# A change to a kernel

A Trainium2 kernel in raw Bass. Each change is traced through the code before it is run; then its result is given, and at the end why.

## The inputs

The reference program's inputs, by name, type and shape:

~~~text
x: float32 [64, 64, 256]
cond_1024: float32 [64, 256]
L0_cond_weight: float32 [512, 512]
L0_cond_bias: float32 [512]
L1_cond_gate_w: float32 [768, 4]
L1_cond_gate_b: float32 [4]
L1_cond_time_w: float32 [256, 8]
L1_cond_time_b: float32 [8]
L1_cond_ew1: float32 [4, 256, 1024]
L1_cond_eb1: float32 [4, 1024]
L1_cond_ew2: float32 [4, 1024, 256]
L1_cond_eb2: float32 [4, 256]
L1_cond_sw1: float32 [256, 1024]
L1_cond_sb1: float32 [1024]
L1_cond_sw2: float32 [1024, 256]
L1_cond_sb2: float32 [256]
~~~

## The kernel

This version passes the check below. Parts that the changes do not touch are left out, as marked.

~~~python
from contextlib import ExitStack
import concourse.bass as bass
from concourse import mybir
F32 = mybir.dt.float32
F32R = mybir.dt.float32r
BF16 = mybir.dt.bfloat16
I32 = mybir.dt.int32
ALU = mybir.AluOpType
ACT = mybir.ActivationFunctionType
AX_X = mybir.AxisListType.X
P = 128
B = 64
T = 64
D = 256
K = D // P
E = 4
HID = 1024
NCH = HID // P
GT = 8
NG = T // GT
NS = NG + 1
QT = 4
SLOTS = 8
WIDE = 12
LAST = 10
HEAD = T // 3
PROP = T - 2 * HEAD
EARLY = [0, 5, 10]
IN_RANGE = "a slot holds the number of the one batch that took it, or 0 or 1"
PHASES = [(0, 0, LAST), (1, 0, 6), (1, 6, LAST)]
LOW_LAG = 3
MAXG = (2 * B + (SLOTS - 1) * E + 3) // SLOTS
NSLOT = MAXG * WIDE
PIECE = 512
KEEP = 448
WCOLS = K * HID
RING = 3
ORDER = [E, 0, 3, 1, 2]
RUNS = [(0, 1, T, T), (0, 2, 2 * HEAD, PROP), (HEAD, 1, T, T - HEAD), (0, 1, T, T)]
TOKS = [n * length for _, n, _, length in RUNS]
MASKED_EXPERT, MASKED_STEP = 1, HEAD
PROP_AT = 2 * HEAD
assert PROP == HEAD + 1
RUN_OF = [0, 0, 3, 1, 2]
WEIGHTS_OF = [1, 1, 2, 3, 4]
LOADS = [2, None, 3, 4, None]
NQ = len(RUN_OF)
END = NQ - 1
SHORT = 5
SPLIT, SPLIT_E = 3, 2
assert RUN_OF[SPLIT] == ORDER[SPLIT_E + 1] == MASKED_EXPERT
PER = [SLOTS, SHORT, SLOTS, WIDE, LAST]
PAIR = 2 * WIDE - 1
COLS = [TOKS[e] * p - (PROP if q == SPLIT else 0) for q, (e, p) in enumerate(zip(RUN_OF, PER))]
MANY = 4096
LESS = SLOTS - SHORT
FEWEST = 3
NC, NJ = 7, 8
def over(values, n):
    return [v for v in values if v < B] + [MANY] * (n - sum(v < B for v in values))
GROUP_AT = [over([SLOTS * j - LESS * a for j in range(FEWEST + a // 3, B)], NC) for a in (1, 2, 3)]
# ... lines 62 to 64 left out
NCNT = len(GROUP_AT)
FIRST_RUN = [[-1, 1, 1, 0, 0, 0, FEWEST + 1 - LESS], [1, 0, 0, 0, 0, 0, FEWEST], [1, 0, 0, 1, 0, 0, FEWEST + 1],
             [1, 0, 0, 1, 1, 0, FEWEST + 2], [1, 0, 0, 1, 1, 1, FEWEST + 3]]
START_OF = [[0] * (NCNT + 1), *FIRST_RUN[1:4], FIRST_RUN[0], FIRST_RUN[4]]
COL_OF = [0, 4, 1, 2, 3, 5]
JUMP_AT = [[SLOTS * j for j in range(1, NJ + 1)], over([SLOTS * j for j in range(1, B)], NJ),
           over([PAIR * j for j in range(1, B)], NJ), over([LAST * j for j in range(1, B)], NJ)]
JUMP = [WIDE - SLOTS, WIDE - SLOTS, 1, WIDE - LAST]
CUT_AT = [j * PAIR + WIDE - 1 for j in range(3)]
assert CUT_AT[-1] + PAIR >= B and COLS[SPLIT] <= 512
POS_AT, LIST_AT = 2, 5
C_FIRST = [2, 3, 0, 1]
FIRST_PIECES = [0, 2, 4, 1, 3, 5, 6, 7]
PIECE_AT = {3: [0], 4: [1], 5: [2, 3], 6: [4], 7: [5], GT: [6], GT + 1: [7]}
PUT_OFF = [[], [], [], [0, 1], [2, 3], [4, 5], [6, 7], [8, 9], [10, 11], [12, 13], [14, 15], [16, 17],
           [18, 20], [19, 21], [22], [23]]
X_PARTS = [[0, 1], [2], [3], []]
X_HIGH_AT = {1: [GT, GT + 1], 2: [GT + 2, GT + 3]}
DVE_LOW = {6: 2, 7: 5, 8: SLOTS}
BOUNDS_AT = {9: (1, 2), 10: (3, 4), 11: (5,)}
C_TRI = 0
C_IOTA = C_TRI + B
C_BIDX = C_IOTA + NSLOT
C_EIGHTS = C_BIDX + 1
C_TIE = C_EIGHTS + NCNT * NC
C_CUM = C_TIE + E * E
C_JUMP = C_CUM + (NQ + 1) * (NCNT + 1)
C_BY = C_JUMP + E * NJ
C_CUT = C_BY + E
C_MASK = C_CUT + len(CUT_AT)
C_END = C_MASK + WIDE + 1
S_B1, S_B2, S_GW, S_TW, S_GB, S_TB, S_B0 = 0, 40, 50, 74, 90, 94, 102
S_END = 106
def cond_resid_kernel(nc, x, w0, w_exp, small, consts, out):
    ctx = ExitStack()
    with ctx:
        def sb(name, shape, dt=F32):
            return ctx.enter_context(nc.sbuf_tensor(name, shape, dt))
        def psum(name, shape):
            return ctx.enter_context(nc.psum_tensor(name, shape, F32))
        def sem(name):
            return ctx.enter_context(nc.semaphore(name))
# ... lines 107 to 117 left out
        pick_w = y_all[0:B, NSLOT:2 * NSLOT]
        raw_w0 = acc[:, 0, 32:64, :].rearrange("p t b -> p (t b)").rearrange("p (k n) -> p k n", n=2 * D)
        stage = sb("stage", [P, RING, PIECE])
        g_f = sb("g_f", [P, 2, 512])
        g_hi = sb("g_hi", [P, 2, 512], F32R)
        g_lo = sb("g_lo", [P, 2, 512], F32R)
        uc = sb("uc", [P, 2, K, B])
        d_t = sb("d_t", [P, K, B])
        first = sb("first", [P, S_END + 2 * K * B])
        par = first[:, 0:S_END]
        h_f = first[:, S_END:S_END + 2 * K * B].rearrange("p (i k b) -> p i k b", i=2, k=K)
        h_r = sb("h_r", [P, K, B])
        h_b = sb("h_b", [P, 3, K, B], BF16)
# ... lines 131 to 145 left out
        zy = psum("zy", [P, 3 * K, 512])
# ... lines 147 to 171 left out
        before = gs[0:B, 86:86 + E]
        cut = gs[0:B, 90:91]
        gslot2 = gs[0:B, 91:92]
        cut3 = gs[0:B, 92:92 + len(CUT_AT)]
        cmp_w = slot_w[0:B, :]
        s_first, s_wx, s_wh, s_con = (sem(n) for n in ("s_first", "s_wx", "s_wh", "s_con"))
        s_x0, s_x4, s_x1, s_x2, s_out = (sem(n) for n in ("s_x0", "s_x4", "s_x1", "s_x2", "s_out"))
        piece_in = [sem(f"piece_in{i}") for i in range(RING)]
        wx_hi, wx_split, bias_ready, warm_ready = (
            sem(n) for n in ("wx_hi", "wx_split", "bias_ready", "warm_ready"))
        opened, seeded_first, seeded_next, seeded = (sem(n) for n in ("opened", "seeded_first", "seeded_next", "seeded"))
        wh_first, wh_rest, wh_mid, wh_split = (
            sem(n) for n in ("wh_first", "wh_rest", "wh_mid", "wh_split"))
        x4_hi, x4_done = sem("x4_hi"), sem("x4_done")
        piece_hi, piece_done = sem("piece_hi"), sem("piece_done")
        raw_read, xs_hi, xa_hi, xs_done = (sem(n) for n in ("raw_read", "xs_hi", "xa_hi", "xs_done"))
        c_done, tanh_c = sem("c_done"), sem("tanh_c")
        z_done, tanh_done, d_done, q_done, h_done = (sem(n) for n in ("z_done", "tanh_done", "d_done", "q_done", "h_done"))
        h1_done, hr_done, h2_done, h3_done = (sem(n) for n in ("h1_done", "hr_done", "h2_done", "h3_done"))
        x1_sum, x1_hi, x1a_hi, x1_done, seg_done = (sem(n) for n in ("x1_sum", "x1_hi", "x1a_hi", "x1_done", "seg_done"))
        l1_done, l2_done, part_done, y_read = sem("l1_done"), sem("l2_done"), sem("part_done"), sem("y_read")
        gelu_done, ghi_done, glo_done = sem("gelu_done"), sem("ghi_done"), sem("glo_done")
        silu_t, silu_done, mod_mm = sem("silu_t"), sem("silu_done"), sem("mod_mm")
        agg_done, gate_mm, nmax_done, exp_done = sem("agg_done"), sem("gate_mm"), sem("nmax_done"), sem("exp_done")
        sel_done, pos_mm, starts_done, pick_done, list_mm, batches_done = (
            sem(n) for n in ("sel_done", "pos_mm", "starts_done", "pick_done", "list_mm", "batches_done"))
        pick_w_done, weight_mm = sem("pick_w_done"), sem("weight_mm")
        dve_math = sem("dve_math")
        gather_done, yw_done, add_done = sem("gather_done"), sem("yw_done"), sem("add_done")
        head_ready, out_ready = sem("head_ready"), sem("out_ready")
        col_done, w_ready, yw_last = sem("col_done"), sem("w_ready"), sem("yw_last")
        NP = 2 * WCOLS // PIECE
        def w_of(i):
            return w_buf[i % 2]
        def kept(part, j, n):
            return w_of(E + 1)[:, part, j * KEEP:j * KEEP + n]
        def chunk_of(j, n, keep):
            if keep:
                return kept(0, j, n), kept(1, j, n)
            return g_hi[:, j % 2, 0:n], g_lo[:, j % 2, 0:n]
        def raw_of(j, n, keep):
            if keep and j % 4 >= 2:
                return stage[:, j % 2, 0:n]
            return g_f[:, j % 2, 0:n]
        def group_bounds(eng, which=range(1, NQ + 1)):
            eng.wait_ge(starts_done, 1)
            return [eng.value_load(starts[0:1, COL_OF[q]:COL_OF[q] + 1], min_val=0, max_val=MAXG) for q in which]
        def y_bank(r):
            return [zy[:, bass.ds(((r + 1) % 2) * K + 2 + k, 1), :].rearrange("p i n -> p (i n)") for k in range(K)]
        def steps_of(q):
            if isinstance(q, int) and q in (0, NS - 1):
                return slice(0, QT) if q == 0 else slice(T - QT, T)
            return bass.ds(q * GT - QT, GT)
        def width(q):
            return (QT if isinstance(q, int) and q in (0, NS - 1) else GT) * B
        def chunk_at(g, i):
            return (g - 1, i + QT) if i < QT else (g, i - QT)
        def first_chunks(i):
            return {QT + 1: [0, 1], QT + 2: [2], QT + 3: [3]}.get(i, [])
        def piece_at(n):
            c = FIRST_PIECES[n] if n < NP else n % NP
            return slice(c * PIECE, (c + 1) * PIECE)
        def pieces_at(j):
            return [[], [0], [1], [2], [3], [4], [5], [6, 7]][j]
        def tokens_of(t, e, b):
            first, n, step, length = RUNS[e]
            v = t[..., first:first + n * length, bass.ds(b, 1)]
            if len(v.shape) == 5:
                v = v.rearrange("p s k (i t) b -> p (s k) i (t b)", i=n)
            else:
                v = v.rearrange("p k (i t) b -> p k i (t b)", i=n)
            return bass.AP(v.tensor, v.offset, [list(v.ap[0]), list(v.ap[1]), [step * B, n], [B, length]])
        def half_of(t, par, b):
            v = t[..., bass.ds(par * PROP_AT, PROP), bass.ds(b, 1)]
            if len(v.shape) == 5:
                return v.rearrange("p s k t b -> p (s k) (t b)")
            return v.rearrange("p k t b -> p k (t b)")
        def slot_cols(q, s):
            n = TOKS[RUN_OF[q]]
            return slice(s * n, COLS[q] if s == PER[q] - 1 else (s + 1) * n)
        def masked_steps(t):
            v = t[:, :, MASKED_STEP:MASKED_STEP + 1]
            return bass.AP(v.tensor, v.offset, [list(v.ap[0]), list(v.ap[1]), [TOKS[MASKED_EXPERT], WIDE]])
        block = ctx.enter_context(nc.Block())
        @block.sync
        def _(sp):
            sp.dma_start(raw_w0[:, K:2 * K], w0[:, K * 2 * D:2 * K * 2 * D].rearrange("p (k n) -> p k n", k=K)).then_inc(s_wh, 16)
            sp.dma_start(acc[:, :, 0:QT], x[:, :, 0:QT]).then_inc(s_x0, 16)
            sp.dma_start(acc[:, :, QT:GT], x[:, :, QT:GT]).then_inc(s_x4, 16)
            sp.dma_start(acc[:, :, GT:T // 2], x[:, :, GT:T // 2]).then_inc(s_x1, 16)
            for n in range(len(ORDER) * NP):
                if n == RING:
                    sp.wait_ge(wx_split, K)
                    sp.wait_ge(wh_split, K)
                    sp.wait_ge(raw_read, 1)
                    sp.dma_start(acc[:, :, T // 2:T], x[:, :, T // 2:T]).then_inc(s_x2, 16)
                    sp.dma_start(con[:], consts).then_inc(s_con, 16)
                if n >= RING:
                    sp.wait_ge(piece_done, n - RING + 1)
                sp.dma_start(stage[:, n % RING], w_exp[ORDER[n // NP], :, piece_at(n)]).then_inc(piece_in[n % RING], 16)
            sp.wait_ge(head_ready, 1)
            sp.dma_start(out[:, :, 0:HEAD], acc[:, :, 0:HEAD]).then_inc(s_out, 16)
            for k in range(K):
                sp.wait_ge(out_ready, k + 1)
                sp.dma_start(out[:, k, HEAD:T], acc[:, k, HEAD:T]).then_inc(s_out, 16)
            sp.wait_ge(s_out, 16 * (1 + K))
        @block.gpsimd
        def _(pool):
            def x_low(s):
                pool.tensor_tensor(x_hl[:, 1, :, bass.ds(s, 1), :], acc[:, :, bass.ds(s, 1), :],
                                   x_hl[:, 0, :, bass.ds(s, 1), :].bitcast(F32), ALU.subtract).then_inc(xs_done, 1)
            def split_x(s, own):
                pool.tensor_copy(x_hl[:, 0, :, bass.ds(s, 1), :], acc[:, :, bass.ds(s, 1), :]).then_inc(xs_hi, 1)
                pool.wait_ge(xs_hi, own)
                x_low(s)
            def add_h(s, i, late=False):
                a = acc[:, :, bass.ds(s, 1), :].rearrange("p k t b -> p k (t b)")
                hi = x_hl[:, 0, :, bass.ds(s, 1), :].rearrange("p k t b -> p k (t b)")
                lo = x_hl[:, 1, :, bass.ds(s, 1), :].rearrange("p k t b -> p k (t b)")
                pool.wait_ge(h3_done if late else h_done, s + 2)
                pool.tensor_tensor(hi, a, h_f[:, 1 - i % 2], ALU.add).then_inc(x1_hi, 1)
                pool.tensor_tensor(a, a, h_f[:, 1 - i % 2], ALU.add).then_inc(x1_sum, 1)
                pool.wait_ge(x1_sum, s + 1)
                pool.tensor_tensor(lo, a, hi.bitcast(F32), ALU.subtract).then_inc(x1_done, 1)
            def head_sum(s):
                a = acc[:, :, s, :]
                pool.wait_ge(h3_done, s + 2)
                pool.tensor_tensor(a, a, h_f[:, 1 - s % 2], ALU.add).then_inc(x1_sum, 1)
            def head_low(s):
                pool.wait_ge(x1a_hi, s + 1)
                pool.tensor_tensor(x_hl[:, 1, :, s, :], acc[:, :, s, :], x_hl[:, 0, :, s, :].bitcast(F32),
                                   ALU.subtract).then_inc(x1_done, 1)
            def add_seg(s, nth):
                a = acc[:, :, bass.ds(s, 1), :].rearrange("p k t b -> p k (t b)")
                sg = seg[:, bass.ds((s * 3 + 2) // 64, 1)].rearrange("p s k b -> p (s k) b")
                pool.wait_ge(seg_done, nth)
                pool.tensor_tensor(sg, sg, a, ALU.add).then_inc(seg_done, 1)
            pool.memset(turn[:], 0.0).then_inc(gather_done, 1)
            pool.memset(seg[:], 0.0).then_inc(seg_done, 1)
            for s in range(GT - 1):
# ... lines 312 to 314 left out
                if s:
                    pool.wait_ge(xa_hi, 2 if s == 1 else s + 2)
                    for t in X_HIGH_AT.get(s, [GT + s + 1]):
                        x_low(t)
# ... lines 319 to 321 left out
            for i in range(GT + QT):
                if i < QT:
                    pool.wait_ge(xa_hi, GT + i + 1)
                    x_low(2 * GT + i)
                else:
# ... lines 327 to 383 left out
        def first_z(a):
            return hp[a][:, 0:2 * K * B].rearrange("p (k t b) -> p k t b", k=K, t=2)
        def z_of(s, i, buf, a):
            if isinstance(s, int) and s < 2:
                return first_z(a)[:, :, s]
            return zb[:, buf, a, :, i % QT, :]
        @block.scalar
        def _(act):
            def seed(buf, done):
                act.activation(zy[:, 2 * buf:2 * buf + 2].rearrange("p a (m n) -> p (a m) n", m=K),
                               bias_z.unsqueeze(2).to_broadcast([P, 2 * K, QT * B]), ACT.Copy).then_inc(done, 1)
            def seed_next(a):
                act.activation(zb[:, 0, a, :, 2:QT].rearrange("p m t b -> p m (t b)"),
                               bias_z[:, a * K:(a + 1) * K].unsqueeze(2).to_broadcast([P, K, (QT - 2) * B]), ACT.Copy).then_inc(seeded_next, 1)
            def seed_half(buf, a, done):
                act.activation(zy[:, 2 * buf + a].rearrange("p (m n) -> p m n", m=K),
                               bias_z[:, a * K:(a + 1) * K].unsqueeze(2).to_broadcast([P, K, QT * B]), ACT.Copy).then_inc(done, 1)
            def tanh(s, i, buf):
                act.wait_ge(c_done, s + 1)
                act.activation(uc[:, 1], z_of(s, i, buf, 1), ACT.Tanh).then_inc(tanh_c, 1)
                act.wait_ge(z_done, s + 1)
                act.activation(uc[:, 0], z_of(s, i, buf, 0), ACT.Tanh, scale=0.5).then_inc(tanh_done, 1)
                if i % QT == QT - 1:
                    act.wait_ge(tanh_c, s + 1)
                    act.wait_ge(tanh_done, s + 1)
                    seed(buf, seeded)
            def gelu_chunk(g, j, e, n, very_first=False, keep=False):
                c = g * NCH + j
                act.wait_ge(l1_done, c + 1)
                if not very_first:
                    act.wait_ge(glo_done, c - 3 if keep and j >= 2 else c - 1)
                act.activation(raw_of(j, n, keep), hp[j % 2][:, 0:n], ACT.Gelu_apprx_tanh,
                               bias=par[:, S_B1 + e * NCH + j:S_B1 + e * NCH + j + 1]).then_inc(gelu_done, 1)
# ... lines 417 to 422 left out
            def x_high(t):
                act.activation(x_hl[:, 0, :, t, :], acc[:, :, t, :], ACT.Copy).then_inc(xa_hi, 1)
            def piece_high(n):
                act.wait_ge(piece_in[n % RING], 16 * (n // RING + 1))
                act.activation(w_of(n // NP)[:, 0, piece_at(n)], stage[:, n % RING], ACT.Copy).then_inc(piece_hi, 1)
            act.dma_start(first[:, 0:S_END + K * B], small).then_inc(s_first, 16)
            act.dma_start(raw_w0[:, 0:K], w0[:, 0:K * 2 * D].rearrange("p (k n) -> p k n", k=K)).then_inc(s_wx, 16)
            act.wait_ge(warm_ready, 1)
            act.activation(gs[:, 64:65], gs[:, 65:66], ACT.Gelu_apprx_tanh)
            act.wait_ge(s_first, 16)
            act.activation(uc[:, 0], h_f[:, 0], ACT.Tanh, scale=0.5).then_inc(silu_t, 1)
            act.wait_ge(opened, 1)
            act.activation(hp[1][:, 0:2 * K * B].rearrange("p (k n) -> p k n", k=K),
                           par[:, S_B0 + K:S_B0 + 2 * K].unsqueeze(2).to_broadcast([P, K, 2 * B]), ACT.Copy).then_inc(seeded_first, 1)
            act.wait_ge(s_wh, 16)
            for k in range(K):
                act.activation(wh[:, 0, k], raw_w0[:, K + k], ACT.Copy).then_inc(wh_first, 1)
            act.wait_ge(bias_ready, 1)
            act.wait_ge(opened, 2)
# ... lines 442 to 445 left out
            for i in range(GT):
                tanh(i, i, i // QT)
                if i == 0:
                    seed_next(0)
                    act.wait_ge(s_wx, 16)
                    for k in range(K):
                        act.activation(wx[:, 0, k], raw_w0[:, k], ACT.Copy).then_inc(wx_hi, 1)
                if i == 1:
                    act.wait_ge(s_x4, 16)
# ... lines 455 to 495 left out
            for q in range(NQ):
                e = RUN_OF[q]
                n = COLS[q]
                with act.Fori(sv[q], sv[q + 1]) as r:
# ... lines 500 to 502 left out
                    elif q < END:
# ... lines 504 to 506 left out
                        with act.Else():
                            for j in range(NCH):
# ... lines 509 to 511 left out
                                for m in pieces_at(j):
                                    piece_high(LOADS[q] * NP + m)
                    else:
                        for j in range(NCH):
                            if j == 2:
                                act.wait_ge(piece_done, len(ORDER) * NP)
                            gelu_chunk(r + NS, j, e, n, keep=True)
            n = TOKS[RUN_OF[END]]
            act.wait_ge(w_ready, 1)
            for i in range(1, len(PHASES)):
                k, a, b = PHASES[i]
                if i < len(PHASES) - 1:
                    act.wait_ge(part_done, (sv[NQ] + NS) * 2)
                else:
# ... lines 526 to 532 left out
        def _(dve):
            count = [0]
            def link(ins):
                count[0] += 1
                ins.then_inc(dve_math, 1)
                dve.wait_ge(dve_math, count[0])
            def split_lo(g, j, n, keep=False):
                c = g * NCH + j
                hi, lo = chunk_of(j, n, keep)
                dve.wait_ge(ghi_done, c + 1)
                dve.tensor_tensor(lo, raw_of(j, n, keep), hi.bitcast(F32), ALU.subtract).then_inc(glo_done, 1)
            def piece_low(n):
                w = w_of(n // NP)
                dve.wait_ge(piece_hi, n + 1)
                dve.tensor_tensor(w[:, 1, piece_at(n)], stage[:, n % RING], w[:, 0, piece_at(n)].bitcast(F32),
                                  ALU.subtract).then_inc(piece_done, 1)
            def split_state(s, h):
                dve.wait_ge(h1_done, s + 2)
                dve.wait_ge(h_done, s + 2)
                dve.tensor_tensor(h_b[:, 1], h, h_b[:, 0], ALU.subtract).then_inc(h2_done, 1)
                dve.tensor_tensor(h_r[:], h, h_b[:, 0], ALU.subtract).then_inc(hr_done, 1)
                dve.wait_ge(hr_done, s + 2)
                dve.wait_ge(h2_done, s + 2)
                dve.tensor_tensor(h_b[:, 2], h_r[:], h_b[:, 1], ALU.subtract).then_inc(h3_done, 1)
            def cell(s, i, first=False):
                dve.wait_ge(tanh_c, s + 1)
                dve.wait_ge(h_done, s + 1)
                dve.tensor_tensor(d_t[:], h_f[:, i % 2], uc[:, 1], ALU.subtract).then_inc(d_done, 1)
                dve.wait_ge(d_done, s + 1)
                dve.wait_ge(tanh_done, s + 1)
                dve.scalar_tensor_tensor(out=d_t[:], in0=uc[:, 0], scalar=1.0, in1=d_t[:],
                                         op0=ALU.add, op1=ALU.mult).then_inc(q_done, 1)
                dve.wait_ge(q_done, s + 1)
                dve.scalar_tensor_tensor(out=h_b[:, 0], in0=d_t[:], scalar=0.5, in1=uc[:, 1],
                                         op0=ALU.mult, op1=ALU.add).then_inc(h1_done, 1)
                if not first:
                    dve.wait_ge(x1_sum, s - 1)
                dve.scalar_tensor_tensor(out=h_f[:, 1 - i % 2], in0=d_t[:], scalar=0.5, in1=uc[:, 1],
                                         op0=ALU.mult, op1=ALU.add).then_inc(h_done, 1)
                split_state(s, h_f[:, 1 - i % 2])
            def shared_out(g, y):
                dve.wait_ge(l2_done, (g + 1) * NCH)
                dve.wait_ge(x1_done, T if isinstance(g, int) and g == NS - 1 else g * GT + QT)
                for k in range(K):
                    a = acc[:, k, steps_of(g), :].rearrange("p t b -> p (t b)")
                    last = dve.scalar_tensor_tensor(out=a, in0=y[k][:, 0:width(g)], scalar=par[:, S_B2 + E * K + k:S_B2 + E * K + k + 1],
                                                    in1=a, op0=ALU.add, op1=ALU.add)
                last.then_inc(y_read, 1)
            dve.memset(gs[:, 65:66], 0.0).then_inc(warm_ready, 1)
            dve.wait_ge(s_first, 16)
            dve.tensor_scalar(bias_z[:, 0:K], par[:, S_B0:S_B0 + K], 1.0, None, ALU.add)
            dve.tensor_copy(bias_z[:, K:2 * K], par[:, S_B0 + K:S_B0 + 2 * K]).then_inc(bias_ready, 1)
            dve.wait_ge(opened, 1)
            dve.tensor_scalar(hp[0][:, 0:2 * K * B].rearrange("p (k n) -> p k n", k=K),
                              par[:, S_B0:S_B0 + K].unsqueeze(2).to_broadcast([P, K, 2 * B]), 1.0, None, ALU.add).then_inc(seeded_first, 1)
            for state in (h_done, h1_done, h2_done, hr_done, h3_done):
                dve.sem_inc(state, 1)
            dve.sem_inc(xs_done, QT)
            dve.wait_ge(silu_t, 1)
            link(dve.scalar_tensor_tensor(out=uc[:, 1], in0=uc[:, 0], scalar=1.0, in1=h_f[:, 0], op0=ALU.add, op1=ALU.mult))
            dve.tensor_scalar(silu, uc[:, 1], 0.5, None, ALU.mult).then_inc(silu_done, 1)
            for k in range(K):
                dve.wait_ge(wh_first, k + 1)
                dve.tensor_tensor(rest[:, k], raw_w0[:, K + k], wh[:, 0, k], ALU.subtract).then_inc(wh_rest, 1)
            for k in range(K):
                dve.wait_ge(wh_mid, k + 1)
                dve.tensor_tensor(wh[:, 2, k], rest[:, k], wh[:, 1, k], ALU.subtract).then_inc(wh_split, 1)
            for i in range(GT):
                cell(i, i, i < 2)
                if i < K:
                    dve.wait_ge(wx_hi, i + 1)
                    dve.tensor_tensor(wx[:, 1, i], raw_w0[:, i], wx[:, 0, i].bitcast(F32), ALU.subtract).then_inc(wx_split, 1)
                if i == K:
                    dve.wait_ge(x4_hi, 1)
# ... lines 607 to 643 left out
            def gate_means():
                dve.wait_ge(seg_done, T + 1)
                dve.memset(ones_f, 1.0)
                link(dve.tensor_tensor(agg[:, 1], seg[:, 0], seg[:, 2], ALU.add))
                link(dve.tensor_tensor(agg[:, 0], agg[:, 1], seg[:, 1], ALU.add))
                link(dve.tensor_tensor(agg[:, 2], seg[:, 1], seg[:, 2], ALU.add))
                link(dve.tensor_scalar(agg[:, 0], agg[:, 0], 1.0 / T, None, ALU.mult))
                dve.tensor_scalar(agg[:, 1:3], agg[:, 1:3], 1.0 / (HEAD + PROP), None, ALU.mult).then_inc(agg_done, 1)
            def gate_logits():
                dve.wait_ge(gate_mm, 1)
                link(dve.tensor_tensor(logit, gp[0:B, 0:E], par[0:B, S_GB:S_GB + E], ALU.add))
                link(dve.scalar_tensor_tensor(out=logit, in0=mod_f[:, 0:E], scalar=1.0, in1=logit, op0=ALU.add, op1=ALU.mult))
                link(dve.tensor_tensor(logit, logit, mod_f[:, E:2 * E], ALU.add))
                link(dve.tensor_reduce(nmax, logit, AX_X, ALU.max))
                dve.tensor_scalar(nmax, nmax, -1.0, None, ALU.mult).then_inc(nmax_done, 1)
            def gate_choice():
                dve.wait_ge(exp_done, 1)
# ... lines 661 to 716 left out
            def gate_weights():
                link(dve.tensor_scalar(pick_w, iota, gslot[:, 0:1], wsel[:, 0:1], ALU.is_equal, ALU.mult))
                for q in range(1, E):
                    link(dve.tensor_scalar(cmp_w, iota, gslot[:, q:q + 1], wsel[:, q:q + 1], ALU.is_equal, ALU.mult))
                    link(dve.tensor_tensor(pick_w, pick_w, cmp_w, ALU.add))
                link(dve.tensor_scalar(cmp_w, iota, gslot2, wsel[:, SPLIT_E:SPLIT_E + 1], ALU.is_equal, ALU.mult))
                dve.tensor_tensor(pick_w, pick_w, cmp_w, ALU.add).then_inc(pick_w_done, 1)
# ... lines 724 to 752 left out
            def weigh_phase(r, q, i):
                e, n = RUN_OF[q], TOKS[RUN_OF[q]]
                k, a, b = PHASES[i]
                bank = y_rest if i == 2 else y_bank(r)[k]
                dve.scalar_tensor_tensor(
                    out=y_w[:, k, a * n:b * n].rearrange("p (s n) -> p s n", n=n),
                    in0=bank[:, a * n:b * n].rearrange("p (s n) -> p s n", n=n),
                    scalar=par[:, S_B2 + e * K + k:S_B2 + e * K + k + 1],
                    in1=slot_w[:, bass.ds(r * WIDE + a, b - a)].unsqueeze(2).to_broadcast([P, b - a, n]),
                    op0=ALU.add, op1=ALU.mult).then_inc(yw_done, 1)
            def weigh(r, q):
                e, n, per = RUN_OF[q], TOKS[RUN_OF[q]], PER[q] - (q == SPLIT)
# ... lines 765 to 769 left out
                else:
                    ws = slot_w[:, bass.ds(r * WIDE, per)].unsqueeze(2).to_broadcast([P, per, n])
                    for k in range(K):
# ... lines 773 to 782 left out
                        last.then_inc(yw_done, k + 1)
                dve.wait_ge(yw_done, (r + 1) * len(PHASES))
                if q == SPLIT:
                    keep = con[:, C_MASK:C_END][:, bass.ds((r - sv[q]) % 2, WIDE)]
                    dve.tensor_tensor(masked_steps(y_w), masked_steps(y_w), keep.unsqueeze(1).to_broadcast([P, K, WIDE]),
                                      ALU.mult).then_inc(y_read, 1)
                else:
                    dve.sem_inc(y_read, 1)
            def order_add(done, s):
                dve.wait_ge(add_done, done + (s if s < 2 else s - 1))
            def batches(at, n):
                return nc.values_load_multi_w_load_instructions(slot_b[0:1, bass.ds(at, n)], engines=(mybir.EngineType.DVE,), min_val=0, max_val=B - 1,
                                                                  skip_runtime_bounds_check_because=IN_RANGE)[1]
# ... lines 796 to 810 left out
            def slots_at(q, per, i):
                cuts = [min((3 if q == END else 2) * c, per) for c in range(NCH)]
                return list(range(cuts[i], cuts[i + 1])) if i + 1 < len(cuts) else []
            def finish_last(r, q, bs):
# ... lines 815 to 817 left out
                dve.wait_ge(col_done, 1)
                dve.tensor_scalar(w_bias, w_col, par[:, S_B2 + e * K + 1:S_B2 + e * K + 2], None, ALU.mult).then_inc(w_ready, 1)
                for i, (k, a, b) in enumerate(PHASES):
                    if i == 0:
                        dve.wait_ge(part_done, (r + NS) * 2 + 1)
                        weigh_phase(r, q, i)
                        dve.wait_ge(yw_done, r * len(PHASES) + 1)
                    for s in range(a, b):
                        if i:
# ... lines 827 to 845 left out
            for q in range(NQ):
                n = COLS[q]
                keep = q == END
                with dve.Fori(sv[q], sv[q + 1]) as r:
# ... lines 850 to 870 left out
                    with dve.Else():
# ... lines 872 to 876 left out
                        else:
                            finish_last(r, q, last_bs)
                if q + 1 < len(EARLY):
                    last_bs += batches(sv[NQ] * WIDE + EARLY[q], EARLY[q + 1] - EARLY[q])
        @block.tensor
        def _(pe):
            def mm(out_, lhsT, rhs, start, stop=False):
                return pe.matmul(out_, lhsT=lhsT, rhs=rhs, start=start, stop=stop, skip_group_check=True)
            def x_part(s, buf, m):
                c = slice(m * P, (m + 1) * P)
                o = zb[:, buf, m // 2, m % 2].rearrange("p t b -> p (t b)")
                for k in range(K):
                    hi = x_hl[:, 0, k, bass.ds(s, QT), :]
                    lo = x_hl[:, 1, k, bass.ds(s, QT), :]
                    mm(o, wx[:, 0, k, c], hi, False)
                    mm(o, wx[:, 1, k, c], hi, False)
                    mm(o, wx[:, 0, k, c], lo, False)
            def x_next(w, part, ms):
                for m in ms:
                    o = zb[:, 1, m // 2, m % 2].rearrange("p t b -> p (t b)")
                    for k in range(K):
                        mm(o, wx[:, w, k, m * P:(m + 1) * P], x_hl[:, part, k, QT:GT, :], False)
            def x_direct(s, m):
                z = first_z(m // 2) if s == 0 else zb[:, 0, m // 2, :, s:s + 2]
                for k in range(K):
                    last = mm(z[:, m % 2].rearrange("p t b -> p (t b)"), raw_w0[:, k, m * P:(m + 1) * P],
                              acc[:, k, s:s + 2].rearrange("p t b -> p (t b)"), False, k == K - 1)
                return last
            def first_step():
                pe.wait_ge(seeded_first, 2)
                pe.wait_ge(s_first, 16)
                pe.wait_ge(s_wh, 16)
                for m in C_FIRST:
                    for k in range(K):
                        mm(z_of(0, 0, 0, m // 2)[:, m % 2], raw_w0[:, K + k, m * P:(m + 1) * P], h_f[:, 0, k], False)
                pe.wait_ge(s_wx, 16)
                pe.wait_ge(s_x0, 16)
                for m in C_FIRST:
                    last = x_direct(0, m)
                    if m == 2 * K - 1:
                        last.then_inc(c_done, 1)
                last.then_inc(z_done, 1)
            def h_part(s, i, buf):
                for a, ready in enumerate((h1_done, h2_done, h3_done)):
                    pe.wait_ge(ready, s + 1)
                    for m in C_FIRST:
                        o = z_of(s, i, buf, m // 2)[:, m % 2]
                        for k in range(K):
                            for b in range(3 - a):
                                last = mm(o, wh[:, b, k, m * P:(m + 1) * P], h_b[:, a, k], False, a == 2)
                        if a == 2 and m == 2 * K - 1:
                            last.then_inc(c_done, 1)
                last.then_inc(z_done, 1)
            def layer1(g, j, w, src, n, very_first=False):
                c = g * NCH + j
                if not very_first:
                    pe.wait_ge(gelu_done, c - 1)
                for k in range(K):
                    o = k * HID + j * P
                    hi, lo = src(0, k), src(1, k)
                    mm(hp[j % 2][:, 0:n], w[:, 0, o:o + P], hi, k == 0)
                    mm(hp[j % 2][:, 0:n], w[:, 1, o:o + P], hi, False)
                    last = mm(hp[j % 2][:, 0:n], w[:, 0, o:o + P], lo, False, k == K - 1)
                last.then_inc(l1_done, 1)
            def layer2(g, j, w, y, n):
                c = g * NCH + j
                pe.wait_ge(ghi_done, c + 1)
                for m in range(K):
                    o = WCOLS + j * D + m * P
                    mm(y[m][:, 0:n], w[:, 0, o:o + P], g_hi[:, j % 2, 0:n], j == 0)
                    mm(y[m][:, 0:n], w[:, 1, o:o + P], g_hi[:, j % 2, 0:n], False)
                pe.wait_ge(glo_done, c + 1)
                for m in range(K):
                    o = WCOLS + j * D + m * P
                    last = mm(y[m][:, 0:n], w[:, 0, o:o + P], g_lo[:, j % 2, 0:n], False, j == NCH - 1)
                    if j == NCH - 1 and m == 0:
                        last.then_inc(part_done, 2)
                last.then_inc(l2_done, 1)
            def phase_hi(i, j, w, y, n):
                k, a, b = PHASES[i]
                o = WCOLS + j * D + k * P
                c = slice(a * n // LAST, b * n // LAST)
                for part in range(2):
                    mm(y[i][:, c], w[:, part, o:o + P], kept(0, j, n)[:, c], j + part == 0)
            def phase_lo(i, j, w, y, n):
                k, a, b = PHASES[i]
                o = WCOLS + j * D + k * P
                c = slice(a * n // LAST, b * n // LAST)
                return mm(y[i][:, c], w[:, 0, o:o + P], kept(1, j, n)[:, c], False, j == NCH - 1)
            def group_src(g):
                return lambda part, k: x_hl[:, part, k, steps_of(g), :]
# ... lines 968 to 970 left out
            for i, bank in enumerate([hp[0], hp[1], zy[:, 4], zy[:, 5], zy[:, 0], zy[:, 1]] + [zy[:, 2], zy[:, 3]] * 5):
                last = mm(bank[:, 0:512], none[:, 0:P], none[:, 0:512], True, True)
                if i in (1, 5, 15):
                    last.then_inc(opened, 1)
            def steps(g, last_group=False):
                head = g if isinstance(g, int) and g < 2 else None
                for i in range(GT):
                    s = g * GT + i
                    if head == 0 and i == 0:
                        first_step()
                    else:
                        if head == 0 and i == 1:
                            pe.wait_ge(wh_split, K)
                        h_part(s, i, i // QT)
                        if head == 0 and i == 1:
                            pe.wait_ge(silu_done, 1)
                            for k in range(K):
                                last = mm(yp[0][0:B, 0:2 * E], silu[:, k * B:(k + 1) * B], par[:, S_TW + 2 * E * k:S_TW + 2 * E * (k + 1)],
                                          k == 0, k == K - 1)
                            last.then_inc(mod_mm, 1)
                    q, j = chunk_at(g, i)
                    if head != 0 and j:
                        if head == 1 and i == 0:
                            pe.wait_ge(piece_done, 6)
                        layer1(q, j, w_of(0), group_src(q), width(q))
                    if head == 0 and i == 0:
                        pe.wait_ge(seeded_next, 1)
                        for m in range(K, 2 * K):
                            x_direct(2, m)
                    elif head == 0 and i == 1:
                        pe.wait_ge(seeded_next, 2)
                        for m in range(K):
                            last = x_direct(2, m)
                        last.then_inc(raw_read, 1)
                    elif head == 0 and i == 2:
                        pe.wait_ge(seeded_next, 3)
                        pe.wait_ge(x4_hi, 1)
                        pe.wait_ge(wx_hi, K)
                        x_next(0, 0, [0, 1])
                        pe.wait_ge(wx_split, K)
                        x_next(1, 0, [0, 1])
                        pe.wait_ge(seeded, 1)
                        x_next(0, 0, [2, 3])
                    elif head == 0 and i == 3:
                        pe.wait_ge(x4_done, 1)
                        x_next(1, 0, [2, 3])
                        x_next(0, 1, range(2 * K))
                    elif not (last_group and i >= QT):
                        if i % QT == 0:
                            pe.wait_ge(seeded, 2 * g + 1 + i // QT)
                            pe.wait_ge(xs_done, s + QT)
                        for m in X_PARTS[i % QT] if head == 0 else [i % QT]:
                            x_part(s - i % QT + QT, (i // QT + 1) % 2, m)
                    if head == 0:
                        if i == QT + 1:
                            pe.wait_ge(x1_done, QT)
                            pe.wait_ge(piece_done, 2)
                        for j in first_chunks(i):
                            layer1(0, j, w_of(0), group_src(0), width(0), j < 2)
                    if head != 0 and j == 0:
                        pe.wait_ge(x1_done, g * GT + QT)
                        layer1(q, j, w_of(0), group_src(q), width(q))
                    if head == 0 and i < QT + 2:
                        continue
                    if head == 0 and i == QT + 2:
                        pe.wait_ge(piece_done, 3)
                    if head == 1 and i in (2, 4):
                        pe.wait_ge(piece_done, 7 if i == 2 else NP)
                    if i < QT + 2:
                        layer2(g - 1, i + 2, w_of(0), y0, width(g - 1))
                    else:
                        if i == QT + 2 and head != 0:
                            pe.wait_ge(y_read, g)
                        layer2(g, i - QT - 2, w_of(0), y0, width(g))
# ... lines 1045 to 1050 left out
            for c in range(T - QT, NS * NCH):
# ... lines 1052 to 1057 left out
                if j == POS_AT:
                    pe.wait_ge(sel_done, 1)
                    mm(gp[:, 2 * E:3 * E], ones_f[0:B], sel, True, True)
                    mm(gp[0:B, E:2 * E], con[0:B, C_TRI:C_TRI + B], sel, False, True).then_inc(pos_mm, 1)
                q = (c - 2) // NCH
                layer2(q, (c - 2) % NCH, w_of(0), y_last if q == NS - 1 else y0, width(q))
# ... lines 1064 to 1071 left out
                if j == LIST_AT:
                    pe.wait_ge(pick_done, 1)
                    mm(lists[0:1, 0:NSLOT], con[0:B, C_BIDX:C_BIDX + 1], pick, True, True).then_inc(list_mm, 1)
            def src_of(r, n):
                return lambda part, k: xg[:, bass.ds(r % 2, 1), part, k, 0:n].rearrange("p i n -> p (i n)")
            def turnover(r, i, n, w, y, r2, n2, w2):
                if n2:
                    pe.wait_ge(piece_done, i * NP + NP // 2)
                    pe.wait_ge(gather_done, r2 + 2)
                for j in range(2):
                    if n2:
                        layer1(r2 + NS, j, w2, src_of(r2, n2), n2)
                    layer2(r + NS, NCH - 2 + j, w, y, n)
            def turnover_halves(r, i, n, w, y, more):
                if more:
                    pe.wait_ge(piece_done, i * NP + NP // 2)
                    pe.wait_ge(gather_done, r + 3)
                for j in range(2):
# ... lines 1090 to 1111 left out
            pe.wait_ge(pick_w_done, 1)
            mm(lists[:, NSLOT:2 * NSLOT], ones_f[0:B], pick_w, True, True).then_inc(weight_mm, 1)
            for q in range(NQ):
                n = COLS[q]
                i = WEIGHTS_OF[q]
                w = w_of(i)
                with pe.Fori(sv[q], sv[q + 1]) as r:
                    y = y_bank(r) + [y_rest]
                    for j in range(2, NCH):
                        layer1(r + NS, j, w, src_of(r, n), n)
                        if j == 2:
                            pe.wait_ge(y_read, r + NS - 1)
                            pe.wait_ge(piece_done, (i + 1) * NP)
                        if q < END:
                            layer2(r + NS, j - 2, w, y, n)
# ... lines 1127 to 1142 left out
def kernel(**inputs):
# ... lines 1144 to 1146 left out
    def rows(a, n):
        a = np.asarray(a)
        return np.ascontiguousarray(a.reshape(n, P, -1).transpose(1, 0, 2).reshape(P, -1))
# ... lines 1150 to 1160 left out
    both = np.concatenate([routed, E + routed])
# ... lines 1162 to 1178 left out
    for name, a in (("x", x), ("w0", w0), ("w_exp", w_exp), ("small", small), ("consts", consts)):
        a = np.ascontiguousarray(a)
        arrays[f"in_{name}"] = a
        args.append(nc.dram_tensor(f"in_{name}", a.shape, mybir.dt.from_np(a.dtype), kind="ExternalInput").ap())
    args.append(nc.dram_tensor("out_y", (P, K, T, B), F32, kind="ExternalOutput").ap())
# ... lines 1184 to 1188 left out
~~~

## The check

Each version is built for the chip and then run in the instruction-level simulator with its race detector on. The run must end, and the outputs must be finite and agree with the reference within bounds. A version can fail by a data race, a semaphore race, a deadlock, NaN or inf, wrong values, a read of memory that it has not written, or a refusal by the build. The simulator fills memory that was never written with NaN and refuses most reads of bytes that still belong to an earlier tile.

## Change 1, to the kernel above

~~~diff
--- before.py
+++ after.py
@@ -79,6 +79,7 @@
 PUT_OFF = [[], [], [], [0, 1], [2, 3], [4, 5], [6, 7], [8, 9], [10, 11], [12, 13], [14, 15], [16, 17],
            [18, 20], [19, 21], [22], [23]]
 X_PARTS = [[0, 1], [2], [3], []]
+WHOLE_AT = (2, 3, 4)
 X_HIGH_AT = {1: [GT, GT + 1], 2: [GT + 2, GT + 3]}
 DVE_LOW = {6: 2, 7: 5, 8: SLOTS}
 BOUNDS_AT = {9: (1, 2), 10: (3, 4), 11: (5,)}
@@ -218,6 +219,8 @@
             return [eng.value_load(starts[0:1, COL_OF[q]:COL_OF[q] + 1], min_val=0, max_val=MAXG) for q in which]
         def y_bank(r):
             return [zy[:, bass.ds(((r + 1) % 2) * K + 2 + k, 1), :].rearrange("p i n -> p (i n)") for k in range(K)]
+        def parted(s):
+            return s + 1 - (sum(t <= s for t in WHOLE_AT) if isinstance(s, int) else len(WHOLE_AT))
         def steps_of(q):
             if isinstance(q, int) and q in (0, NS - 1):
                 return slice(0, QT) if q == 0 else slice(T - QT, T)
@@ -260,7 +263,7 @@
             sp.dma_start(acc[:, :, QT:GT], x[:, :, QT:GT]).then_inc(s_x4, 16)
             sp.dma_start(acc[:, :, GT:T // 2], x[:, :, GT:T // 2]).then_inc(s_x1, 16)
             for n in range(len(ORDER) * NP):
-                if n == RING:
+                if n == NP:
                     sp.wait_ge(wx_split, K)
                     sp.wait_ge(wh_split, K)
                     sp.wait_ge(raw_read, 1)
@@ -288,14 +291,17 @@
                 a = acc[:, :, bass.ds(s, 1), :].rearrange("p k t b -> p k (t b)")
                 hi = x_hl[:, 0, :, bass.ds(s, 1), :].rearrange("p k t b -> p k (t b)")
                 lo = x_hl[:, 1, :, bass.ds(s, 1), :].rearrange("p k t b -> p k (t b)")
-                pool.wait_ge(h3_done if late else h_done, s + 2)
+                pool.wait_ge(h3_done, parted(s + 1)) if late else pool.wait_ge(h_done, s + 2)
                 pool.tensor_tensor(hi, a, h_f[:, 1 - i % 2], ALU.add).then_inc(x1_hi, 1)
                 pool.tensor_tensor(a, a, h_f[:, 1 - i % 2], ALU.add).then_inc(x1_sum, 1)
                 pool.wait_ge(x1_sum, s + 1)
                 pool.tensor_tensor(lo, a, hi.bitcast(F32), ALU.subtract).then_inc(x1_done, 1)
             def head_sum(s):
                 a = acc[:, :, s, :]
-                pool.wait_ge(h3_done, s + 2)
+                if s + 1 in WHOLE_AT:
+                    pool.wait_ge(h_done, s + 2)
+                else:
+                    pool.wait_ge(h3_done, parted(s + 1))
                 pool.tensor_tensor(a, a, h_f[:, 1 - s % 2], ALU.add).then_inc(x1_sum, 1)
             def head_low(s):
                 pool.wait_ge(x1a_hi, s + 1)
@@ -547,12 +553,12 @@
                 dve.tensor_tensor(w[:, 1, piece_at(n)], stage[:, n % RING], w[:, 0, piece_at(n)].bitcast(F32),
                                   ALU.subtract).then_inc(piece_done, 1)
             def split_state(s, h):
-                dve.wait_ge(h1_done, s + 2)
+                dve.wait_ge(h1_done, parted(s + 1))
                 dve.wait_ge(h_done, s + 2)
                 dve.tensor_tensor(h_b[:, 1], h, h_b[:, 0], ALU.subtract).then_inc(h2_done, 1)
                 dve.tensor_tensor(h_r[:], h, h_b[:, 0], ALU.subtract).then_inc(hr_done, 1)
-                dve.wait_ge(hr_done, s + 2)
-                dve.wait_ge(h2_done, s + 2)
+                dve.wait_ge(hr_done, parted(s + 1))
+                dve.wait_ge(h2_done, parted(s + 1))
                 dve.tensor_tensor(h_b[:, 2], h_r[:], h_b[:, 1], ALU.subtract).then_inc(h3_done, 1)
             def cell(s, i, first=False):
                 dve.wait_ge(tanh_c, s + 1)
@@ -563,13 +569,16 @@
                 dve.scalar_tensor_tensor(out=d_t[:], in0=uc[:, 0], scalar=1.0, in1=d_t[:],
                                          op0=ALU.add, op1=ALU.mult).then_inc(q_done, 1)
                 dve.wait_ge(q_done, s + 1)
-                dve.scalar_tensor_tensor(out=h_b[:, 0], in0=d_t[:], scalar=0.5, in1=uc[:, 1],
-                                         op0=ALU.mult, op1=ALU.add).then_inc(h1_done, 1)
+                whole = isinstance(s, int) and s + 1 in WHOLE_AT
+                if not whole:
+                    dve.scalar_tensor_tensor(out=h_b[:, 0], in0=d_t[:], scalar=0.5, in1=uc[:, 1],
+                                             op0=ALU.mult, op1=ALU.add).then_inc(h1_done, 1)
                 if not first:
                     dve.wait_ge(x1_sum, s - 1)
                 dve.scalar_tensor_tensor(out=h_f[:, 1 - i % 2], in0=d_t[:], scalar=0.5, in1=uc[:, 1],
                                          op0=ALU.mult, op1=ALU.add).then_inc(h_done, 1)
-                split_state(s, h_f[:, 1 - i % 2])
+                if not whole:
+                    split_state(s, h_f[:, 1 - i % 2])
             def shared_out(g, y):
                 dve.wait_ge(l2_done, (g + 1) * NCH)
                 dve.wait_ge(x1_done, T if isinstance(g, int) and g == NS - 1 else g * GT + QT)
@@ -918,7 +927,7 @@
                 last.then_inc(z_done, 1)
             def h_part(s, i, buf):
                 for a, ready in enumerate((h1_done, h2_done, h3_done)):
-                    pe.wait_ge(ready, s + 1)
+                    pe.wait_ge(ready, parted(s))
                     for m in C_FIRST:
                         o = z_of(s, i, buf, m // 2)[:, m % 2]
                         for k in range(K):
@@ -927,6 +936,16 @@
                         if a == 2 and m == 2 * K - 1:
                             last.then_inc(c_done, 1)
                 last.then_inc(z_done, 1)
+            def h_whole(s, i):
+                pe.wait_ge(h_done, s + 1)
+                for m in C_FIRST:
+                    for k in range(K):
+                        last = mm(z_of(s, i, 0, m // 2)[:, m % 2], raw_w0[:, K + k, m * P:(m + 1) * P], h_f[:, i % 2, k], False)
+                    if m == 2 * K - 1:
+                        last.then_inc(c_done, 1)
+                last.then_inc(z_done, 1)
+                if s == WHOLE_AT[-1]:
+                    pe.sem_inc(raw_read, 1)
             def layer1(g, j, w, src, n, very_first=False):
                 c = g * NCH + j
                 if not very_first:
@@ -981,7 +1000,10 @@
                     else:
                         if head == 0 and i == 1:
                             pe.wait_ge(wh_split, K)
-                        h_part(s, i, i // QT)
+                        if head == 0 and i in WHOLE_AT:
+                            h_whole(s, i)
+                        else:
+                            h_part(s, i, i // QT)
                         if head == 0 and i == 1:
                             pe.wait_ge(silu_done, 1)
                             for k in range(K):
@@ -1000,8 +1022,7 @@
                     elif head == 0 and i == 1:
                         pe.wait_ge(seeded_next, 2)
                         for m in range(K):
-                            last = x_direct(2, m)
-                        last.then_inc(raw_read, 1)
+                            x_direct(2, m)
                     elif head == 0 and i == 2:
                         pe.wait_ge(seeded_next, 3)
                         pe.wait_ge(x4_hi, 1)
~~~

### Trace

1. Hunks in order:
   - `WHOLE_AT = (2, 3, 4)` is new, and `parted(s)` returns reduced semaphore counts.
   - The SP gate for the second half of `x` and for `con` moves from n = RING = 3 to n = NP = 2*2048/512 = 8.
   - `add_h` and `head_sum` change their waits on `h3_done` and `h_done`.
   - `split_state` waits on `h1_done`, `hr_done` and `h2_done` through `parted`.
   - `cell` skips the write of `h_b[:, 0]` and `split_state` when s+1 is in `WHOLE_AT`.
   - `h_part` waits through `parted`.
   - New `h_whole` multiplies `raw_w0` by `h_f` into `z_of(s, i, 0, ...)`, increments `c_done` and `z_done`, and signals `raw_read` with `pe.sem_inc`.
   - `steps` calls `h_whole` for i in 2, 3, 4; `x_direct(2)` no longer increments `raw_read`.

2. Do the reduced counts agree? `dve.sem_inc(state, 1)` starts each state semaphore at 1. `cell(0)` takes `h1_done` to 2. `cell(1)`, `cell(2)` and `cell(3)` are whole and leave it alone. `cell(4)` takes it to 3. `parted(1)` = 2, and `parted(2)`, `parted(3)` and `parted(4)` stay at 2, while `parted(5)` = 6-3 = 3. `h_part` at s=1 waits 2 and at s=5 waits 3. `split_state(4)` waits `parted(5)` = 3. For a symbolic s, `parted(s+1)` = s-1, and after `cell(s)` the count is s+2-3 = s-1. `h_done` is still incremented at every step. The counts match throughout.

3. Is each `h_f` half right for `h_whole`? `cell(s-1)` writes `h_f[:, 1 - (i-1) % 2]`, which is half i%2: for i=2 half 0, for i=3 half 1, for i=4 half 0. `h_whole` waits `h_done >= s+1`, which is exactly that cell's increment after the initial 1. The next writer of that half is `cell(s+1)`, which waits `tanh_done >= s+2`. That follows `z_done >= s+2`, so the step-s matmuls have completed (the Trainium skill, TensorE page, states matmuls start and complete in program order). No hazard here. The fp32 operands `raw_w0` and `h_f` are the same pair `first_step` already multiplies, so they are legal.

4. Does the pool still order its sums? `head_sum(1)` waits `h_done >= 3`, given by `cell(1)`; `head_sum(2)` waits 4 and `head_sum(3)` waits 5. These are the cells that write the half being read. The PE reads of `acc` columns 2 and 3 in `x_direct(2)` occur in PE steps 0 and 1, before the `z_done` that `cell(2)` depends on. So the write in `head_sum(2)` follows them. Closed.

5. Can the second half of `x` overwrite `raw_w0`, which lies in `acc[:, 0, 32:64]`, while `h_whole` still reads it? `pe.sem_inc(raw_read, 1)` is a separate sequencer operation with no wait before it; the Trainium skill's PSUM page says such an increment only follows dispatch, so alone it is not a completion signal. Another order may cover it: at n=7 SP has waited `piece_done >= 5`, and `PIECE_AT` lists piece 4 under 6. If that key is the step, piece 4 is split around DVE step 6, after `cell(5)` at least. `cell(5)` waits on `tanh_done >= 6`, hence `z_done >= 6`, hence step 4's matmuls are complete. The DVE lines that use `PIECE_AT` are left out (607 to 643), so this cover is likely but not visible. No verdict rests on it.

6. Can SP hang at n=8? `wx_split`, `wh_split` and `raw_read` come from steps up to 4, none of which is shown to need piece 8, `con` or time steps 32 and up. Pieces 0 to 7 now flow without that gate into `stage`, from n = RING on each behind `piece_done`. No cycle is visible.

7. Which PSUM region does `h_whole` write? `z_of(s, i, buf, a)` returns `zb[:, buf, a, :, i % QT, :]` for s >= 2. The new call is `z_of(s, i, 0, m // 2)`, with buf fixed at 0. For s=2 and s=3, i//QT = 0 and columns 2 and 3 of buffer 0 are right. For s=4, i=4: i//QT = 1 and i%QT = 0, so the old call `h_part(s, i, i // QT)` used `zb[:, 1, a, :, 0]`, whereas `h_whole(4, 4)` writes `zb[:, 0, a, :, 0]`. The reader is `tanh(i, i, i // QT)`, at i=4 reading `zb[:, 1, a, :, 0]`, which holds the seed and the `x_next` product (it writes `zb[:, 1, ...]` from `x_hl` columns QT to GT). The recurrent term of step 4 is therefore missing from what `tanh` reads, and sits in the wrong buffer.

8. What else touches buffer 0 at that moment? On ACT, `tanh(3, 3, 0)` has i % QT == QT-1, so it waits `tanh_c >= 4` and `tanh_done >= 4`, then runs `seed(0, seeded)`, which writes `zy[:, 0:2]`. `seed_half` addresses `zy[:, 2 * buf + a]` in the same two-level form as `zb`, and `seed_next` fills `zb[:, 0, a]`; the line that defines `zb` is left out, but the reseeding of a buffer the recurrence then uses shows they share banks 0 and 1.

9. Is that seed ordered with `h_whole` at step 4? Both are released by the same event. `tanh_done` = 4 lets ACT start the seed, and lets DVE run `cell(3)`, whose `h_done` reaches 5. `h_whole(4)` waits only `pe.wait_ge(h_done, 5)`. The PE wait that covers the seed, `pe.wait_ge(seeded, 2 * g + 1 + i // QT)`, asks for 2 at g=0, i=4, but it stands after the `h_whole` call in `steps`, ahead of `x_part`. `cell(3)` never waits on `seeded`. In the other direction, nothing makes the seed wait for these matmuls: `z_done >= 5` is first waited on in `tanh(4)`, after the seed was issued. So an ACT write and PE writes of the same bytes in banks 0 and 1 have no order, which the Trainium skill's PSUM page also calls a bank collision. In the passing code step 4 went to buffer 1, away from this seed.

10. Weighing: the unordered ACT and PE writes to `zb[:, 0]` at step 4 exist on every schedule and are met early. Wrong values would follow too, since step 4 loses its recurrent product and step 8 may gain it. With the race detector on, the race should be reported before outputs are compared. The `raw_read` signal is a lesser risk. The forecast is a data race on PSUM banks 0 and 1.

Verdict before the run: it fails with a data race (chance of passing: 4 in 100).

### Result

The version failed with a data race.

~~~text
PsumBankConflict: PSUM bank conflict (core 0): PE WRITE(zy) and the earlier Activation WRITE(zy) both use PSUM bank 1, partitions 0-31, and nothing orders them: the earlier instruction is Activation instruction #31 and engine PE is only synchronized with Activation instructions through #30.
Prior Instruction I-1738 : ACT Activation wait:S[tanh_done]>=4 out=[dt.float32@zy_set:[[3072, 128], [1, 1024]]] in=[dt.float32@gs_set+82:[[96, 128], [1, 4], [0, 256]], 0, 1, 0] func=ActivationFunctionType.Copy  update:S[seeded]++1
Current Instruction I-6390 :  PE Matmult wait:S[h_done]>=5 out=[dt.float32@zy_set+512:[[3072, 128], [1, 64]]] in=[dt.float32@first_set+106:[[362, 128], [1, 64]], dt.float32@acc_set+3328:[[8192, 128], [1, 128]]] start_tensor_calc=False stop_tensor_calc=False tile_size=(128, 128) tile_position=(0, 0) 
~~~

## Trying a fix

Steps 7 to 9 already found this fault: PE's matmul, released by h_done at 5, is `h_whole(4, 4)` writing `zb[:, 0]` where step 4 needs buffer 1. It meets the ACT seed on bank 1, released by tanh_done at 4. The buffer must follow `i // QT`. Step 5's bare `sem_inc` gets a completion wait.

~~~diff
--- before.py
+++ after.py
@@ -941,9 +941,10 @@
                 for m in C_FIRST:
                     for k in range(K):
-                        last = mm(z_of(s, i, 0, m // 2)[:, m % 2], raw_w0[:, K + k, m * P:(m + 1) * P], h_f[:, i % 2, k], False)
+                        last = mm(z_of(s, i, i // QT, m // 2)[:, m % 2], raw_w0[:, K + k, m * P:(m + 1) * P], h_f[:, i % 2, k], False)
                     if m == 2 * K - 1:
                         last.then_inc(c_done, 1)
                 last.then_inc(z_done, 1)
                 if s == WHOLE_AT[-1]:
+                    pe.wait_ge(z_done, s + 1)
                     pe.sem_inc(raw_read, 1)
             def layer1(g, j, w, src, n, very_first=False):
~~~

Steps 2 and 3 keep buffer 0; step 4 now adds onto the seed and `x_next` product that `tanh` reads in buffer 1, away from the seed of banks 0 and 1. The wait for `z_done` at 5 puts `raw_read` behind the completed reads of `raw_w0`, and depends only on matmuls already issued, so it adds no cycle. Left-out lines may still hide another reader, or a count of a state semaphore that no longer matches; that risk is small. Chance of passing: 88 in 100.

The patched version passed the check.

The run confirms that the patched version passes the check; it was not run on a chip. Sending step 4 to buffer 1 cures the fault and keeps the change whole. The added wait on `z_done` makes `raw_read` a completion signal. No run tested that hunk alone, and whether it was needed rests on the left-out lines that use `PIECE_AT`. It gives up PE's freedom to issue past step 4's matmuls before they complete.

## Why change 1 failed

The message supplies the deciding rule: accesses by two engines to one PSUM bank and the same partitions conflict unless something orders them. Before the change, `h_part(s, i, i // QT)` sent step 4 to buffer 1, away from the seed of buffer 0.

The Trainium skill's PSUM page says that an overlap raises `PSUM_COLLISION` and mostly drops an ACT write. A chip would be harmed even without overlap, because the code leaves step 4 without its recurrent term (not run).

The trace in hindsight. The forecast was right. Steps 7 to 9 decided it, and they hold. Step 8 inferred that `zb` shares banks 0 and 1, its definition being left out; `zy_set+512` in the message confirms it for bank 1.

Step 5 left `pe.sem_inc(raw_read, 1)` open because the lines using `PIECE_AT` are left out. The first run stopped earlier and does not settle it. The patched version removes the doubt by waiting for `z_done` at 5, an increment attached to step 4's last matmul, so its pass does not show whether the bare increment was covered. The wrong values forecast in step 10 were not observed, since the failing run ended at the race.

To carry over. When a new variant replaces a call that took a buffer index, evaluate that index at every step routed to it, and compare it with what the reader uses and with any refill of that buffer that nothing orders against the new write.
